# A change to a kernel

A Trainium2 kernel in raw Bass. Each change is traced through the code before it is run; then its result is given, and at the end why.

## The inputs

The reference program's inputs, by name, type and shape:

~~~text
L0_attn_x: float32 [2, 1024, 512]
L0_attn_Wq: float32 [512, 512]
L0_attn_Wk: float32 [512, 512]
L0_attn_Wv: float32 [512, 512]
L0_attn_Wg: float32 [512, 512]
L0_attn_Wo: float32 [512, 512]
L0_attn_gamma: float32 [512]
L0_attn_beta: float32 [512]
L0_ffn_base_w: float32 [512, 512]
L0_ffn_base_b: float32 [512]
L0_ffn_router_w: float32 [8, 512]
L0_ffn_router_b: float32 [8]
L0_ffn_lora_A: float32 [8, 512, 16]
L0_ffn_lora_B: float32 [8, 16, 512]
L1_attn_Wq: float32 [512, 512]
L1_attn_Wk: float32 [512, 512]
L1_attn_Wv: float32 [512, 512]
L1_attn_Wo: float32 [512, 512]
L1_attn_Wbeta: float32 [512, 16]
L1_attn_ln_w: float32 [16, 32]
L1_attn_ln_b: float32 [16, 32]
L1_attn_Wg1: float32 [512, 32]
L1_attn_Wg2: float32 [32, 512]
L1_attn_norm_w: float32 [512]
L1_ffn_gate_weight: float32 [16, 512]
L1_ffn_e_score_correction_bias: float32 [16]
L1_ffn_gate_proj: float32 [16, 352, 512]
L1_ffn_up_proj: float32 [16, 352, 512]
L1_ffn_down_proj: float32 [16, 512, 352]
L1_ffn_shared_gate_w: float32 [704, 512]
L1_ffn_shared_up_w: float32 [704, 512]
L1_ffn_shared_down_w: float32 [512, 704]
~~~

## The kernel

This version passes the check below. Parts that the changes do not touch are left out, as marked.

~~~python
from contextlib import ExitStack
import numpy as np
import concourse.bass as bass
from concourse import mybir
ALU = mybir.AluOpType
# ... lines 6 to 11 stand in the diff
B, L, D, H = 2, 1024, 512, 16
DH = D // H
KC = D // P
NT = L // P
HG = P // DH
SUB = 32
NSUB = P // SUB
EXPERTS, RANK = 8, 16
FULL_RATE = 256
TTT = 16
NCH = P // TTT
# ... lines 23 to 31 stand in the diff
    def __init__(self, nc, name, per):
        self.sem, self.per = nc.alloc_semaphore(name=name), per
    def now(self, i):
        return i * self.per + self.per
    def last(self, i):
        return i * self.per
    def part(self, i, k):
        return i * self.per + k
class Phase:
    def __init__(self, nc, name):
        self.nc, self.name, self.counters, self.stack = nc, name, [], ExitStack()
# ... lines 43 to 48 left out
    def sb(self, name, shape, dt=F32):
        return self.stack.enter_context(self.nc.sbuf_tensor(f"{self.name}_{name}", shape, dt))
    def sb2(self, name, shape, dt=F32):
# ... lines 52 to 55 left out
    def end(self):
        self.nc.clear_and_free_semaphores([s.sem for s in self.counters])
        self.nc.all_engine_barrier()
        self.stack.close()
def exact3(pe, out, hi, lo, whi, wlo, start=True, stop=True, n=KC):
    for c in range(n):
        pe.matmul(out, hi(c), whi(c), start=start and c == 0, stop=False, skip_group_check=True)
        pe.matmul(out, lo(c), whi(c), start=False, stop=False, skip_group_check=True)
        last = pe.matmul(out, hi(c), wlo(c), start=False, stop=stop and c == n - 1, skip_group_check=True)
    return last
def load_split(nc, name, parts, stage_cols=D * KC):
    stack = ExitStack()
    NSTAGE = 4 if stage_cols > D else 8
    stage = [stack.enter_context(nc.sbuf_tensor(f"{name}_stage{k}", [P, stage_cols], F32)) for k in range(NSTAGE)]
    landed = [nc.alloc_semaphore(name=f"{name}_landed{k}") for k in range(NSTAGE)]
    leading = nc.alloc_semaphore(name=f"{name}_leading")
    trailing = nc.alloc_semaphore(name=f"{name}_trailing")
# ... lines 73 to 75 left out
    with nc.Block() as block:
        @block.sync
        def _(sp):
            for n, (src, hi, lo) in enumerate(parts):
                if n >= NSTAGE:
                    sp.wait_ge(trailing, n - NSTAGE + 1)
                sp.dma_start(stage[n % NSTAGE][0:src.shape[0], 0:src.shape[1]], src).then_inc(landed[n % NSTAGE], 16)
        @block.scalar
        def _(act):
            for n, (src, hi, lo) in enumerate(parts):
                act.wait_ge(landed[n % NSTAGE], 16 * (n // NSTAGE + 1))
                nc.scalar.copy(hi, view(n, src, hi)).then_inc(leading, 1)
# ... lines 88 to 95 left out
    nc.clear_and_free_semaphores([*landed, leading, trailing])
    nc.all_engine_barrier()
    stack.close()
class Norm:
    def __init__(self, ph, name, b, eps):
        self.eps = eps
        self.st = ph.sb(f"{name}_st{b}", [P, 6])
        self.mv = ph.sb(f"{name}_mv{b}", [P, 2])
        self.w = ph.sb(f"{name}_w{b}", [P, 5])
        self.stat, self.mean, self.var, self.log, self.guess, self.n1, self.n2, self.rstd = (
            ph.counter(f"{name}_{n}{b}") for n in ("stat", "mean", "var", "log", "guess", "n1", "n2", "rstd"))
# ... lines 107 to 129 left out
class Chain:
    def __init__(self, nc, name):
        self.sem, self.count = nc.alloc_semaphore(name=name), 0
# ... lines 133 to 136 left out
class RowNorm:
    def __init__(self, nc, ph, name, eps):
        self.nc, self.eps = nc, eps
        self.st, self.mv, self.w = ph.sb(f"{name}_st", [P, 6]), ph.sb(f"{name}_mv", [P, 2]), ph.sb(f"{name}_w", [P, 5])
        self.chain, self.log = Chain(nc, f"{name}_chain"), Chain(nc, f"{name}_log")
        self.var, self.guess = nc.alloc_semaphore(name=f"{name}_var"), nc.alloc_semaphore(name=f"{name}_guess")
    def semaphores(self):
        return [self.chain.sem, self.log.sem, self.var, self.guess]
# ... lines 145 to 160 left out
def gated_recurrence(nc, K, bank, a):
    top = ExitStack()
    N = B * NT
# ... lines 164 to 168 left out
    ph = Phase(nc, "gla")
# ... lines 170 to 172 left out
    ident, cum, sel = ph.sb("ident", [P, P]), ph.sb("cum", [P, P]), ph.sb("sel", [P, NSUB + 1])
# ... lines 174 to 182 left out
    Shx, own = ph.sb("Shx", [P, NSUB, KC, HG, DH]), ph.sb("own", [P, HG])
# ... lines 184 to 198 left out
    with nc.Block() as block:
# ... lines 200 to 254 left out
        def _(act):
# ... lines 256 to 297 left out
            def turned(n):
# ... lines 299 to 365 left out
                nc.vector.tensor_tensor(xTl[n % 2][:], xT[n % 2][:], xTh[n % 2][:].bitcast(F32), ALU.subtract).then_inc(s["xl"], 1)
# ... lines 367 to 573 left out
def lora_and_projections(nc, K, bank, a):
    top = ExitStack()
# ... lines 576 to 582 left out
    ph = Phase(nc, "ffn")
    LOADS = 4
    bk = [bank[0:4], bank[4:8]]
    ident = ph.sb("ident", [P, P])
    base_b, router_b = ph.sb("base_b", [P, D]), ph.sb("router_b", [P, EXPERTS])
    order = ph.sb("order", [P, EXPERTS])
# ... lines 589 to 591 left out
    xh, xl = ph.sb2("xh", [P, KC, P], F32R), ph.sb2("xl", [P, KC, P], F32R)
# ... lines 593 to 604 left out
    kk, own = ph.sb2("kk", [P, D]), ph.sb("own", [P, HG])
    def spread(dst, src):
# ... lines 607 to 620 left out
    consts = ph.counter("consts", 16 * 8)
# ... lines 622 to 626 left out
    with nc.Block() as block:
# ... lines 628 to 895 left out
        def _(pe):
# ... lines 897 to 900 left out
            def turned(b, src, dst, made):
# ... lines 902 to 971 left out
def ttt_recurrence(nc, K, bank, a):
    ST, NI = NCH, NT
    STEPS, FIRST = ST * NI, 4
    ph = Phase(nc, "ttt")
# ... lines 976 to 992 left out
    s = {n: nc.alloc_semaphore(name=f"ttt_{n}") for n in ("consts", "first", "keys0", "goals0", "zero", "still", "eps", "w2", "s0")}
# ... lines 994 to 1035 left out
    with nc.Block() as block:
        @block.sync
        def _(sp):
# ... lines 1039 to 1070 left out
            def store(i):
                for h in range(HALVES):
                    sp.wait_ge(done["qh"][h], ST * (i + 1))
                for b in range(B):
                    dst = rows("qh", i)[b * P:(b + 1) * P, :].rearrange("(n t) (j e) -> j t n e", t=TTT, j=HG)
# ... lines 1076 to 1334 left out
def attention_output(nc, K, bank, a, acc, xh, xl):
    N = B * NT
    ph = Phase(nc, "out")
    wf, wh, wl = ph.sb("w_raw", [P, KC, D]), ph.sb("w_hi", [P, KC, D], F32R), ph.sb("w_lo", [P, KC, D], F32R)
    tb, ob, xb = bank[0:2], bank[2:5], bank[5:7]
    ident, norm_w = ph.sb("ident", [P, P]), ph.sb("norm_w", [P, KC])
# ... lines 1341 to 1353 left out
    stored = nc.alloc_semaphore(name="out_stored")
# ... lines 1355 to 1358 left out
    def placed(v):
# ... lines 1360 to 1362 left out
    with nc.Block() as block:
# ... lines 1364 to 1405 left out
        def _(act):
# ... lines 1407 to 1420 left out
            def lead(n):
# ... lines 1422 to 1439 left out
            act.wait_ge(s["consts"], 16 * 4)
# ... lines 1441 to 1462 left out
        def _(dve):
# ... lines 1464 to 1466 left out
            def summed(n):
                dve.wait_ge(s["sq"], n + 1)
                nc.vector.tensor_reduce(w[n % 2][:, 1], heads_of(sq[n % 2][:]), AX, ALU.add).then_inc(s["s2"], 1)
            def gated(n):
# ... lines 1471 to 1480 left out
                nc.vector.tensor_tensor(by_place(og[n % 3][:]), placed(x[:]), placed(qg[n % 2][:]), ALU.add).then_inc(s["og"], 1)
            def summed_out(n):
                dve.wait_ge(s["so"], n + 1)
                nc.vector.tensor_reduce(w[n % 2][:, 3], heads_of(so[n % 2][:]), AX, ALU.add).then_inc(s["s3"], 1)
            def unit(n):
# ... lines 1486 to 1488 left out
            def trail(n):
# ... lines 1490 to 1504 left out
            def column_trail(n):
                dve.wait_ge(s["xh"], n + 1)
                nc.vector.tensor_tensor(xl[:, :, n * P:(n + 1) * P], xb[n % 2][:].rearrange("p (c t) -> p c t", c=KC),
                                        xh[:, :, n * P:(n + 1) * P].bitcast(F32), ALU.subtract).then_inc(s["xl"], 1)
            summed(0)
            gated(0)
            dve.wait_ge(s["consts"], 16 * 4)
# ... lines 1512 to 1533 left out
            dve.wait_ge(s["xl"], N)
        @block.tensor
        def _(pe):
            pe.wait_ge(s["consts"], 16 * 4)
            for n in range(N + 2):
# ... lines 1539 to 1545 left out
                if n >= 2:
                    pe.wait_ge(s["x3"], n - 1)
                    if n >= 4:
                        pe.wait_ge(s["xl"], n - 3)
# ... lines 1550 to 1552 left out
                if n < N:
# ... lines 1554 to 1556 left out
                    pe.matmul(ob[n % 3][:], ident[:], x2[n % LOADS][:], start=True, stop=False, skip_group_check=True)
                    if n == 0:
                        pe.wait_ge(s["wl"], KC)
                    pe.wait_ge(s["ol"], n + 1)
                    exact3(pe, ob[n % 3][:], lambda c: oh[n % 2][:, c, :], lambda c: ol[n % 2][:, c, :],
                           lambda c: wh[:, c, :], lambda c: wl[:, c, :], start=False).then_inc(s["o"], 1)
    nc.clear_and_free_semaphores([*s.values(), *rows_in, *x2_in, stored])
# ... lines 1564 to 1575 stand in the diff
        self.c1, self.c2 = ph.sb("c1", [P, N, MOE_E, MOE_E]), ph.sb("c2", [P, N // 2, MOE_E, MOE_E])
        self.rank, self.sel = ph.sb("rank", [P, N, MOE_E]), ph.sb("sel", [P, N, MOE_E])
# ... lines 1578 to 1589 stand in the diff
        self.dve.wait_ge(self.chain, self.count)
    def view(self, c, *dims):
        n = int(np.prod(dims))
        names = "abc"[:len(dims)]
        flat = c[:].rearrange("p n e f -> p (n e f)")[:, 0:n]
        return flat.rearrange("p (" + " ".join(names) + ") -> p " + " ".join(names), **dict(zip(names, dims)))
    def groups(self):
        nc, N = self.nc, B * NT
        self.dve.wait_ge(self.scored, 1)
# ... lines 1599 to 1604 left out
    def equal_before(self, vals, m, lower):
        shape, a1 = [P, B * NT, m, m], self.view(self.c1, B * NT, m * m)
# ... lines 1607 to 1609 left out
    def larger(self, vals, m):
        half = B * NT // 2
        shape, a1, a2 = [P, half, m, m], self.view(self.c1, B * NT, m * m), self.view(self.c2, half, m * m)
# ... lines 1613 to 1618 left out
        N = B * NT
# ... lines 1620 to 1630 left out
    def choice(self):
        self.ranks(MOE_E)
        self.nc.vector.tensor_scalar(self.sel[:], self.rank[:], TOP - 0.5, None, ALU.is_lt).then_inc(self.chosen, 1)
    def weights(self):
        nc, N, sc = self.nc, B * NT, self.sc
        self.dve.wait_ge(self.chosen, 1)
# ... lines 1637 to 1642 left out
    def counts(self):
        nc, N = self.nc, B * NT
        self.dve.wait_ge(self.counted, 2)
        nc.vector.tensor_copy(self.slot[:].rearrange("p n e -> p (n e)"), self.bank[6][:, 0:N * MOE_E]).then_inc(self.counts_read, 1)
        nc.vector.tensor_copy(self.each[:].rearrange("p n e -> p (n e)"), self.bank[7][:, 0:N * MOE_E]).then_inc(self.counts_read, 1)
    def earlier_tiles(self):
        nc, N = self.nc, B * NT
        self.dve.wait_ge(self.counts_read, 2)
        shape, low = [P, N, MOE_E, N], self.low16[:].rearrange("p (n m) -> p n m", n=N)
# ... lines 1652 to 1658 left out
    def slots(self):
        nc, N, NK = self.nc, B * NT, B * NT * P // SLOTS
# ... lines 1661 to 1667 left out
        self.link(nc.vector.tensor_reduce(self.base[:], self.c1[:, 0], AX, ALU.add))
        self.link(nc.vector.tensor_tensor(self.taken[:], self.taken[:], self.base[:], ALU.add))
        self.link(nc.vector.scalar_tensor_tensor(self.slot[:], self.base[:].unsqueeze(1).to_broadcast([P, N, MOE_E]), float(SLOTS), self.slot[:],
                                                 ALU.mult, ALU.add))
    def slots_of_tokens(self):
        nc, shape = self.nc, [P, B * NT, TOP, MOE_E]
        a1, a2 = self.view(self.c1, *shape[1:]), self.view(self.c2, *shape[1:])
# ... lines 1675 to 1682 stand in the diff
        self.link(nc.vector.tensor_tensor(a1, self.rank[:].unsqueeze(2).to_broadcast(shape),
                                          self.order[:, 0:TOP].unsqueeze(1).unsqueeze(3).to_broadcast(shape), ALU.is_equal))
        self.link(nc.vector.tensor_tensor(a2, a1, self.sc[:].unsqueeze(2).to_broadcast(shape), ALU.mult))
        self.link(nc.vector.tensor_reduce(self.w6[:], a2, AX, ALU.add))
    def rows_of_tiles(self):
        nc, a1, row, of_tile = self.nc, self.view(self.c1, TILES, MOE_E), self.row, self.of_tile
        self.link(nc.vector.tensor_tensor(a1, self.taken[:].unsqueeze(1).to_broadcast([P, TILES, MOE_E]),
                                          self.tiles[:].unsqueeze(2).to_broadcast([P, TILES, MOE_E]), ALU.is_le))
        self.link(nc.vector.tensor_reduce(of_tile[:], a1, AX, ALU.add))
        self.link(nc.vector.tensor_scalar(of_tile[:], of_tile[:], MOE_E - 1.0, None, ALU.min))
        self.link(nc.vector.memset(row[:, 0:2], 0.0))
        self.link(nc.vector.tensor_tensor(row[:, 2:], of_tile[:, 2:], of_tile[:, 0:TILES - 2], ALU.is_equal))
# ... lines 1695 to 1701 stand in the diff
    GU, DN = 2 * KC * MOE_I, 3 * D
    guf, guh, gul = ph.sb("guf", [P, GU]), ph.sb("guh", [P, 2, KC, MOE_I], F32R), ph.sb("gul", [P, 2, KC, MOE_I], F32R)
    dnf, dnh, dnl = ph.sb("dnf", [P, DN]), ph.sb("dnh", [P, 3, D], F32R), ph.sb("dnl", [P, 3, D], F32R)
    ih, il = ph.sb("ih", [P, 3, TB], F32R), ph.sb("il", [P, 3, TB], F32R)
# ... lines 1706 to 1722 stand in the diff
            with sp.Fori(1, NS + 1) as i:
                sp.wait_ge(s["gul"].sem, s["gul"].last(i))
                sp.wait_ge(s["guh"].sem, s["guh"].last(i))
                sp.dma_start(guf[:], a["GU"][bass.ds((i + (MOE_E - 1)) * P, P), :]).then_inc(s["gu_in"].sem, 16)
# ... lines 1727 to 1744 stand in the diff
                for c, (at_, m) in enumerate(ICH):
                    yield k, blk, c, at_, m
                    k += 1
        @block.scalar
# ... lines 1749 to 1773 stand in the diff
                nc.scalar.copy(logits[:, blk * TB:(blk + 1) * TB], bank[blk][0:MOE_E, :]).then_inc(logits_out, 1)
# ... lines 1775 to 1783 stand in the diff
                for n in range(blk * TB // P, (blk + 1) * TB // P):
                    if n == N - 2 and i < NS:
                        trail_of_weights(i + 1)
                    dve.wait_ge(s["dn"].sem, s["dn"].part(i, n + 1))
                    dve.wait_ge(s["acc"].sem, s["acc"].part(i, n + 1 - N))
                    nc.vector.tensor_tensor(acc[:, n], bank[6 + n % 2][:], acc[:, n], ALU.add).then_inc(s["acc"].sem, 1)
            def trail_of_weights(i):
                dve.wait_ge(s["guh"].sem, s["guh"].now(i))
                nc.vector.tensor_tensor(gul[:].rearrange("p a c n -> p (a c n)"), guf[:],
                                        guh[:].bitcast(F32).rearrange("p a c n -> p (a c n)"), ALU.subtract).then_inc(s["gul"].sem, 1)
# ... lines 1794 to 1800 stand in the diff
                    nc.vector.tensor_tensor(il[0:m, c], sil[k % 2][0:m], ih[0:m, c].bitcast(F32), ALU.subtract).then_inc(s["il"].sem, 1)
                    if k == 1:
                        dve.wait_ge(s["dnh"].sem, s["dnh"].now(i))
                        nc.vector.tensor_tensor(dnl[:].rearrange("p c n -> p (c n)"), dnf[:],
                                                dnh[:].bitcast(F32).rearrange("p c n -> p (c n)"), ALU.subtract).then_inc(s["dnl"].sem, 1)
                    if blk == NB - 1 and c == 2:
                        add(i, blk)
                    if k in beside:
                        beside[k]()
            dve.wait_ge(gate_in, 16)
            flat = "p c e -> p (c e)"
            nc.vector.tensor_copy(gh[:].rearrange(flat), gf[:]).then_inc(lead, 1)
# ... lines 1813 to 1819 stand in the diff
                2: lambda: routing.equal_before(routing.sfc[:], MOE_E, routing.low16),
                3: lambda: routing.larger(routing.sfc[:], MOE_E),
                4: routing.choice,
                5: routing.counts,
                6: routing.earlier_tiles,
                7: routing.place_in_expert,
# ... lines 1826 to 1837 stand in the diff
                pe.wait_ge(s["dnl"].sem, s["dnl"].now(i))
                pe.wait_ge(s["il"].sem, s["il"].part(i, len(ICH) * (blk + 1)))
                for n in range(blk * TB // P, (blk + 1) * TB // P):
                    pe.wait_ge(s["acc"].sem, s["acc"].part(i, n - 1))
                    t = slice(n * P - blk * TB, (n + 1) * P - blk * TB)
                    for q, (o, m) in enumerate(ICH):
                        last = exact3(pe, bank[6 + n % 2][:], lambda _: ih[0:m, q, t], lambda _: il[0:m, q, t],
                                      lambda _: dnh[0:m, q, :], lambda _: dnl[0:m, q, :], start=(q == 0), stop=(q == 2), n=1)
                    last.then_inc(s["dn"].sem, 1)
# ... lines 1847 to 1862 stand in the diff
                for k, m in ((6, before), (7, ones)):
                    pe.matmul(bank[k][:, 0:N * MOE_E], m[:], routing.sel[:].rearrange("p n e -> p (n e)"), start=True, stop=True).then_inc(routing.counted, 1)
                pe.wait_ge(routing.counts_read, 2)
            pe.wait_ge(trail, 1)
# ... lines 1867 to 1886 stand in the diff
    ph = Phase(nc, "routed")
    GU, DN, NR = 2 * KC * MOE_I, 3 * D, (MOE_E + NS) * P
    guf, dnf = ph.sb2("guf", [P, GU]), ph.sb2("dnf", [P, DN])
    guh, gul = ph.sb2("guh", [P, 2, KC, MOE_I], F32R), ph.sb2("gul", [P, 2, KC, MOE_I], F32R)
    dnh, dnl = ph.sb2("dnh", [P, 3, D], F32R), ph.sb2("dnl", [P, 3, D], F32R)
    x, xh, xl = ph.sb2("x", [P, 2, D]), ph.sb2("xh", [P, KC, SLOTS], F32R), ph.sb2("xl", [P, KC, SLOTS], F32R)
    ih, il = ph.sb2("ih", [P, 3, SLOTS], F32R), ph.sb2("il", [P, 3, SLOTS], F32R)
    sil = ph.sb2("sil", [P, SLOTS])
    y = ph.sb2("y", [P, 2, D])
    zero, ident = ph.sb("zero", [P, DN]), ph.sb("ident", [P, P])
# ... lines 1897 to 1901 left out
    x_in, gu_in, dn_in, y_out = ([nc.alloc_semaphore(name=f"routed_{n}{q}") for q in range(2)] for n in ("x_in", "gu_in", "dn_in", "y_out"))
    asked, consts, zeroed = (nc.alloc_semaphore(name=f"routed_{n}") for n in ("asked", "consts", "zeroed"))
    with nc.Block() as block:
        @block.sync
        def _(sp):
            sp.dma_start(ident[:], K["ident"]).then_inc(consts, 16)
        @block.gpsimd
        def _(pool):
            ph.credit(pool)
            def tokens(q):
                for h in range(2):
                    nc.gpsimd.indirect_dma_start(x[q][:, h], None, a["x3"], bass.IndirectOffsetOnAxis(ap=xi[q][:, h:h + 1], axis=0)).then_inc(x_in[q], 16)
            def weights(dst, src, q, landed):
                nc.gpsimd.indirect_dma_start(dst[q][:], None, a[src], bass.IndirectOffsetOnAxis(ap=wi[q][:], axis=0),
                                             bounds_check=NR - 1, oob_is_err=False).then_inc(landed[q], 16)
            def products(q):
                for h in range(2):
                    nc.gpsimd.indirect_dma_start(a["y"], bass.IndirectOffsetOnAxis(ap=yi[q][:, h:h + 1], axis=0), y[q][:, h], None,
                                                 bounds_check=B * L * TOP - 1, oob_is_err=False).then_inc(y_out[q], 16)
# ... lines 1921 to 1928 left out
            with pool.Fori(1, PAIRS + 1) as i:
                for r in range(2):
# ... lines 1931 to 1933 left out
                    pool.wait_ge(s["gul"].sem, s["gul"].part(i, r + 1))
# ... lines 1935 to 1948 left out
        def _(act):
# ... lines 1950 to 1955 left out
            nc.scalar.copy(guh[0][:].rearrange("p a c n -> p (a c n)"), guf[0][:]).then_inc(s["guh"].sem, 1)
            act.wait_ge(s["turned"].sem, s["turned"].part(1, 1))
            turned_lead(0, s["xh"].sem)
            with act.Fori(1, PAIRS + 1) as i:
                for r in range(2):
# ... lines 1961 to 1963 left out
                    nc.scalar.copy(guh[q][:].rearrange("p a c n -> p (a c n)"), guf[q][:]).then_inc(s["guh"].sem, 1)
                    for c, (o, m) in enumerate(ICH):
                        act.wait_ge(s["gu"].sem, s["gu"].part(i, 3 * r + c + 1))
                        act.wait_ge(s["il"].sem, s["il"].part(i, 3 * r + c - 1))
                        nc.scalar.activation(sil[(3 * r + c) % 2][0:m], gu_bank[c][0:m, 0:SLOTS], ACT.Silu).then_inc(s["sil"].sem, 1)
                        if c == 0:
                            act.wait_ge(dn_in[r], 16 * i)
                            act.wait_ge(s["dn"].sem, s["dn"].part(i, 2 * r))
                            nc.scalar.copy(dnh[r][:].rearrange("p c n -> p (c n)"), dnf[r][:]).then_inc(s["dnh"].sem, 1)
                        act.wait_ge(s["prod"].sem, s["prod"].part(i, 3 * r + c + 1))
                        nc.scalar.copy(ih[r][0:m, c], sil[(3 * r + c) % 2][0:m]).then_inc(s["ih"].sem, 1)
                    act.wait_ge(s["turned"].sem, s["turned"].part(i, r + 2))
                    turned_lead(q, s["xh"].sem)
                    act.wait_ge(y_out[r], 32 * i)
                    for h in range(2):
                        act.wait_ge(s["dn"].sem, s["dn"].part(i, 2 * r + h + 1))
                        nc.scalar.copy(y[r][:, h], y_bank[h][:]).then_inc(s["y"].sem, 1)
        @block.vector
        def _(dve):
# ... lines 1983 to 1988 left out
            for q in range(2):
                nc.vector.tensor_copy(xi[q][:], x_row[:, :, q]).then_inc(zeroed, 1)
                nc.vector.tensor_copy(wi[q][:], expert_row[:, q:q + 1]).then_inc(zeroed, 1)
                nc.vector.tensor_copy(yi[q][:], y_row[:, :, 0]).then_inc(zeroed, 1)
            nc.vector.memset(zero[:], 0.0).then_inc(zeroed, 1)
            dve.wait_ge(zeroed, 7)
            for dst in (dnh[1], dnl[1], ih[1], il[1]):
                nc.vector.tensor_copy(dst[:].rearrange("p c n -> p (c n)"), zero[:, 0:3 * dst.shape[2]]).then_inc(zeroed, 1)
            for q in range(2):
                nc.vector.tensor_copy(y[q][:].rearrange("p h d -> p (h d)"), zero[:, 0:2 * D]).then_inc(zeroed, 1)
            dve.wait_ge(s["guh"].sem, s["guh"].part(1, 1))
            nc.vector.tensor_tensor(gul[0][:].rearrange("p a c n -> p (a c n)"), guf[0][:],
                                    guh[0][:].bitcast(F32).rearrange("p a c n -> p (a c n)"), ALU.subtract).then_inc(s["gul"].sem, 1)
            dve.wait_ge(s["xh"].sem, s["xh"].part(1, 1))
            turned_trail(0, s["xl"].sem)
            with dve.Fori(1, PAIRS + 1) as i:
                for r in range(2):
                    q = 1 - r
                    dve.wait_ge(s["turned"].sem, s["turned"].part(i, r + 1))
                    dve.wait_ge(s["guh"].sem, s["guh"].part(i, r + 1))
# ... lines 2009 to 2013 left out
                    dve.wait_ge(s["guh"].sem, s["guh"].part(i, r + 2))
                    nc.vector.tensor_tensor(gul[q][:].rearrange("p a c n -> p (a c n)"), guf[q][:],
                                            guh[q][:].bitcast(F32).rearrange("p a c n -> p (a c n)"), ALU.subtract).then_inc(s["gul"].sem, 1)
                    for c, (o, m) in enumerate(ICH):
                        k = (3 * r + c) % 2
                        dve.wait_ge(s["sil"].sem, s["sil"].part(i, 3 * r + c + 1))
                        nc.vector.tensor_tensor(sil[k][0:m], sil[k][0:m], gu_bank[c][0:m, SLOTS:], ALU.mult).then_inc(s["prod"].sem, 1)
# ... lines 2021 to 2026 left out
                    dve.wait_ge(s["xh"].sem, s["xh"].part(i, r + 2))
                    turned_trail(q, s["xl"].sem)
        @block.tensor
        def _(pe):
            def turn(q):
# ... lines 2032 to 2035 left out
                last.then_inc(s["turned"].sem, 1)
            pe.wait_ge(consts, 16)
# ... lines 2038 to 2040 left out
            with pe.Fori(1, PAIRS + 1) as i:
                for r in range(2):
                    q = 1 - r
                    pe.wait_ge(s["gul"].sem, s["gul"].part(i, r + 1))
                    pe.wait_ge(s["xl"].sem, s["xl"].part(i, r + 1))
                    for c, (o, m) in enumerate(ICH):
                        pe.wait_ge(s["prod"].sem, s["prod"].part(i, 3 * r + c - 2))
# ... lines 2048 to 2062 left out
    nc.clear_and_free_semaphores([*x_in, *gu_in, *dn_in, *y_out, asked, consts, zeroed])
    ph.end()
def last_stage(nc, a, acc, w6):
    N = B * NT
    ph = Phase(nc, "last")
# ... lines 2068 to 2070 left out
    added, stats, aggr, root, negated, centred, inv, done, stored = (
        nc.alloc_semaphore(name=f"last_{n}") for n in ("added", "stats", "aggr", "root", "negated", "centred", "inv", "done", "stored"))
    y_in = [nc.alloc_semaphore(name=f"last_y_in{k}") for k in range(4)]
    with nc.Block() as block:
        @block.sync
        def _(sp):
            rows = a["y"].rearrange("(n p j) d -> n p (j d)", p=P, j=TOP)
            for n in range(N):
                if n >= 4:
                    sp.wait_ge(added, ((n - 4) // 2 + 1) * 2 * TOP)
                sp.dma_start(y[n % 4][:].rearrange("p j d -> p (j d)"), rows[n]).then_inc(y_in[n % 4], 16)
        @block.vector
        def _(dve):
# ... lines 2084 to 2087 left out
            for m in range(N // 2):
                for j in range(TOP):
                    for n in (2 * m, 2 * m + 1):
                        if j == 0:
                            dve.wait_ge(y_in[n % 4], 16 * (n // 4 + 1))
                        else:
                            dve.wait_ge(added, 2 * (m * TOP + j) - 1 + n % 2)
                        nc.vector.scalar_tensor_tensor(acc[:, n], y[n % 4][:, j], w6[:, n, j:j + 1], acc[:, n], ALU.mult, ALU.add).then_inc(added, 1)
                for n in (2 * m, 2 * m + 1):
                    dve.wait_ge(added, 2 * (m + 1) * TOP - 1 + n % 2)
                    nc.vector.bn_stats(st[:, n], acc[:, n]).then_inc(stats, 1)
# ... lines 2099 to 2105 left out
        def _(act):
# ... lines 2107 to 2112 left out
            def normed(m):
                for n in (2 * m, 2 * m + 1):
                    act.wait_ge(negated, n + 1)
                    nc.scalar.activation(acc[:, n], acc[:, n], ACT.Identity, bias=less[:, n:n + 1]).then_inc(centred, 1)
                act.wait_ge(inv, m + 1)
                for n in (2 * m, 2 * m + 1):
                    act.wait_ge(centred, n + 1)
                    nc.scalar.activation(acc[:, n], acc[:, n], ACT.Copy, scale=rs[:, 1, n:n + 1]).then_inc(done, 1)
# ... lines 2121 to 2126 left out
        def _(pool):
            for n in range(N):
                i, b = n // B, n % B
                pool.wait_ge(done, n + 1)
                pool.dma_start(a["out"][b, i * P:(i + 1) * P, :], acc[:, n]).then_inc(stored, 16)
            pool.wait_ge(stored, 16 * N)
    ph.stack.close()
def shape_constants():
    N = B * NT
    tok = np.arange(P)
    sub, mid = tok // SUB, (tok // SUB) * SUB + SUB // 2 - 1
    src, dst = tok[:, None], tok[None, :]
# ... lines 2139 to 2143 left out
    return {
# ... lines 2145 to 2147 left out
        "causal": tok[:, None] % SUB <= np.arange(SUB)[None, :],
        "tri": ((tok[:, None] // TTT) % HG == tok[None, :HG * TTT] // TTT) & (tok[:, None] % TTT <= tok[None, :HG * TTT] % TTT),
        "seq": tok[:, None] // (HG * TTT) == np.arange(2)[None, :],
        "low4": np.broadcast_to(np.tri(MOE_G, k=-1).reshape(1, -1), (P, MOE_G ** 2)),
        "low16": np.broadcast_to(np.tri(MOE_E, k=-1).reshape(1, -1), (P, MOE_E ** 2)),
        "own": tok[:, None] // DH == np.arange(HG)[None, :],
# ... lines 2154 to 2165 stand in the diff
    return np.ascontiguousarray(w.reshape(n, P, -1).transpose(1, 0, 2).reshape(P, -1))
def layout(x):
    x = {k: np.asarray(v) for k, v in x.items()}
    tok = x["L0_attn_x"].reshape(B, NT, P, D).transpose(1, 0, 2, 3)
    a = {"x": tok.reshape(-1, D)}
    a["xT"] = tok.reshape(NT, B, P, KC, P).transpose(0, 1, 4, 3, 2).reshape(-1, D)
# ... lines 2172 to 2201 left out
    a = {k: np.ascontiguousarray(v) for k, v in a.items()}
    a.update({k: np.ascontiguousarray(v.astype(np.float32)) for k, v in shape_constants().items()})
    return a
def build(nc, a, out):
    N = B * L
    for name, cols in (("x1", D), ("x2", D), ("q3", D), ("qs", HG * D), ("ks", HG * D), ("te", H * (DH + 1)), ("sg", D), ("qh", D),
# ... lines 2208 to 2214 stand in the diff
        bank = [ctx.enter_context(nc.psum_tensor(f"bank{k}", [P, D], F32)) for k in range(8)]
        gated_recurrence(nc, a, bank, a)
        lora_and_projections(nc, a, bank, a)
        ttt_recurrence(nc, a, bank, a)
        top, columns = ExitStack(), ExitStack()
# ... lines 2220 to 2233 stand in the diff
        top.close()
def kernel(**inputs):
    import concourse.bacc as bacc
    from concourse.bass_utils import run_bass_kernel_spmd
    nc = bacc.Bacc("TRN2", target_bir_lowering=False, num_devices=1)
    arrays = layout(inputs)
# ... lines 2240 to 2244 left out
~~~

## The check

Each version is built for the chip and then run in the instruction-level simulator with its race detector on. The run must end, and the outputs must be finite and agree with the reference within bounds. A version can fail by a data race, a semaphore race, a deadlock, NaN or inf, wrong values, a read of memory that it has not written, or a refusal by the build. The simulator fills memory that was never written with NaN and refuses most reads of bytes that still belong to an earlier tile. The race detector takes semaphore waits and drains, with what follows from them, as order. Queue order serves between TensorE's matmuls and transposes, except in the row-tile case below; on another engine it does not order a compute instruction's write after an earlier compute instruction's read, whatever the distance. It also counts as data races, when nothing orders them, two engines on one PSUM bank and 32-partition quadrant, reads included; two matmuls from different row tiles of one tiling mode into one bank and quadrant; and two Pool instructions in which different Q7 cores both read or both write the same 16 partitions, the cores being counted from each operand's start partition. A wait on an engine's compute instruction covers its earlier compute instructions. Most reads of SBUF or PSUM bytes last written under another tensor's name are refused, padding included.

## Change 1, to the kernel above

~~~diff
--- before.py
+++ after.py
@@ -6,6 +6,7 @@
 ACT = mybir.ActivationFunctionType
 F32 = mybir.dt.float32
 F32R = mybir.dt.float32r
+BF16 = mybir.dt.bfloat16
 U32 = mybir.dt.uint32
 AX = mybir.AxisListType.X
 P = 128
@@ -23,9 +24,12 @@
 MOE_E, MOE_I, MOE_G, TOP = 16, 352, 4, 6
 NS = 2
 SLOTS = 2 * P
+ROUND = float(3 << 22)
 FULL = (B * L * TOP + MOE_E * (SLOTS - 1)) // SLOTS
 PAIRS = (FULL + 2) // 2
 TILES = 2 * PAIRS + 2
+HIGH = P // 2
+CODES, OWN = 5, 2
 NOWHERE = 1 << 16
 ICH = [(0, 128), (128, 128), (256, 96)]
 class Counter:
@@ -1564,12 +1568,12 @@
     nc.all_engine_barrier()
     ph.stack.close()
 class Routing:
-    def __init__(self, nc, ph, dve, bank, w6, slot6, expert_row):
+    def __init__(self, nc, ph, dve, bank, w6, expert_row):
         N = B * NT
-        self.nc, self.dve, self.bank, self.w6, self.slot6, self.expert_row = nc, dve, bank, w6, slot6, expert_row
+        self.nc, self.dve, self.bank, self.w6, self.expert_row = nc, dve, bank, w6, expert_row
         self.bias = ph.sb("bias", [P, MOE_E])
         self.low4, self.low16 = ph.sb("low4", [P, 16]), ph.sb("low16", [P, MOE_E * MOE_E])
-        self.order, self.token = ph.sb("order", [P, EXPERTS]), ph.sb("token", [P, 1])
+        self.order, self.token = ph.sb("order", [P, EXPERTS]), ph.sb("token", [P, 2])
         self.filled, self.tiles = ph.sb("filled", [P, N * P // SLOTS]), ph.sb("tiles", [P, TILES])
         self.sc, self.sfc = ph.sb("sc", [P, N, MOE_E]), ph.sb("sfc", [P, N, MOE_E])
         self.pairs, self.gs = ph.sb("pairs", [P, N * MOE_G, 6]), ph.sb("gs", [P, N, MOE_G])
@@ -1578,12 +1582,24 @@
         self.tot, self.inv = ph.sb("tot", [P, N]), ph.sb("inv", [P, N])
         self.each, self.slot = ph.sb("each", [P, N, MOE_E]), ph.sb("slot", [P, N, MOE_E])
         self.load, self.taken, self.base = ph.sb("load", [P, MOE_E]), ph.sb("taken", [P, MOE_E]), ph.sb("base", [P, MOE_E])
-        self.slot_f, self.of_tile, self.row = ph.sb("slot_f", [P, N, TOP]), ph.sb("of_tile", [P, TILES]), ph.sb("row", [P, TILES])
-        self.scored, self.chain, self.chosen, self.counted, self.counts_read, self.placed = (
-            nc.alloc_semaphore(name=f"route_{n}") for n in ("scored", "chain", "chosen", "counted", "counts_read", "placed"))
+        self.slot_f, self.tile_f = (ph.sb(n, [P, N * TOP]) for n in ("slot_f", "tile_f"))
+        self.within, self.code = ph.sb("within", [P, SLOTS], BF16), ph.sb("code", [P, N * TOP])
+        flat1, flat2 = (c[:].rearrange("p n e f -> p (n e f)") for c in (self.c1, self.c2))
+        of_rows, own, codes, slots = TILES * MOE_E, TOP * HIGH, TOP * HIGH, TOP * SLOTS // 2
+        self.own_tile = [flat1[:, of_rows + k * own:of_rows + (k + 1) * own].rearrange("p (j t) -> p j t", j=TOP) for k in range(OWN)]
+        at = of_rows + OWN * own
+        self.tile_codes = [flat1[:, at + k * codes:at + (k + 1) * codes].bitcast(BF16).rearrange("p (j v t) -> p j v t", j=TOP, v=2)
+                           for k in range(CODES)]
+        self.own_slot = [flat2[:, k * slots:(k + 1) * slots].bitcast(BF16).rearrange("p (j t) -> p j t", j=TOP) for k in range(OWN)]
+        rest = flat2[:, OWN * slots:]
+        self.table = rest[:, 0:SLOTS]
+        self.block, self.spread = (rest[:, SLOTS + k * P:SLOTS + (k + 1) * P].rearrange("p (h t) -> p h t", h=2) for k in range(2))
+        self.of_tile, self.row = ph.sb("of_tile", [P, TILES]), ph.sb("row", [P, TILES])
+        self.scored, self.chain, self.chosen, self.counted, self.counts_read, self.placed, self.coded, self.listed, self.owned, self.slotted = (
+            nc.alloc_semaphore(name=f"route_{n}") for n in ("scored", "chain", "chosen", "counted", "counts_read", "placed", "coded", "listed", "owned", "slotted"))
         self.count = 0
     def semaphores(self):
-        return [self.scored, self.chain, self.chosen, self.counted, self.counts_read, self.placed]
+        return [self.scored, self.chain, self.chosen, self.counted, self.counts_read, self.placed, self.coded, self.listed, self.owned, self.slotted]
     def link(self, ins):
         self.count += 1
         ins.then_inc(self.chain, 1)
@@ -1675,8 +1691,26 @@
         self.link(nc.vector.tensor_tensor(a1, self.rank[:].unsqueeze(2).to_broadcast(shape),
                                           self.order[:, 0:TOP].unsqueeze(1).unsqueeze(3).to_broadcast(shape), ALU.is_equal))
         self.link(nc.vector.tensor_tensor(a2, a1, self.slot[:].unsqueeze(2).to_broadcast(shape), ALU.mult))
-        self.link(nc.vector.tensor_reduce(self.slot_f[:], a2, AX, ALU.add))
-        nc.vector.tensor_copy(self.slot6[:], self.slot_f[:]).then_inc(self.placed, 1)
+        self.link(nc.vector.tensor_reduce(self.slot_f[:].rearrange("p (n j) -> p n j", j=TOP), a2, AX, ALU.add))
+        self.whole(self.tile_f[:], self.slot_f[:], SLOTS)
+        nc.vector.scalar_tensor_tensor(self.slot_f[:], self.tile_f[:], -float(SLOTS), self.slot_f[:], ALU.mult, ALU.add).then_inc(self.placed, 1)
+    def whole(self, out, x, d):
+        nc = self.nc
+        self.link(nc.vector.tensor_scalar(out, x, 1.0 / d, -(d - 1) / (2.0 * d), ALU.mult, ALU.add))
+        self.link(nc.vector.tensor_scalar(out, out, ROUND, None, ALU.add))
+        self.link(nc.vector.tensor_scalar(out, out, -ROUND, None, ALU.add))
+    def rows_of_choices(self, blocks):
+        nc, shape = self.nc, [P, TOP, HIGH]
+        for n in blocks:
+            if n >= OWN:
+                self.dve.wait_ge(self.coded, 2 * (n - OWN + 1))
+            nc.vector.tensor_tensor(self.own_tile[n % OWN], self.tiles[:, 0:HIGH].unsqueeze(1).to_broadcast(shape),
+                                    self.tile_f[:, n * TOP:(n + 1) * TOP].unsqueeze(2).to_broadcast(shape), ALU.is_equal).then_inc(self.owned, 1)
+            if n >= OWN:
+                self.dve.wait_ge(self.listed, n - OWN + 1)
+            for j in range(TOP):
+                last = nc.vector.tensor_scalar(self.own_slot[n % OWN][:, j], self.within[:], self.slot_f[:, n * TOP + j:n * TOP + j + 1], None, ALU.is_equal)
+            last.then_inc(self.slotted, 1)
     def weights_of_tokens(self):
         nc, shape = self.nc, [P, B * NT, TOP, MOE_E]
         a1, a2 = self.view(self.c1, *shape[1:]), self.view(self.c2, *shape[1:])
@@ -1695,7 +1729,7 @@
         self.link(nc.vector.tensor_scalar(row[:], row[:], float(NOWHERE), self.token[:, 0:1], ALU.mult, ALU.add))
         self.link(nc.vector.scalar_tensor_tensor(row[:], of_tile[:], float(P), row[:], ALU.mult, ALU.add))
         self.link(nc.vector.tensor_copy(self.expert_row[:], row[:]))
-def shared_experts(nc, K, bank, a, acc, w6, slot6, x_row, y_row, expert_row, xh, xl):
+def shared_experts(nc, K, bank, a, acc, w6, x_row, y_row, expert_row, xh, xl):
     N, NB = B * NT, 4
     TB = N * P // NB
     ph = Phase(nc, "moe")
@@ -1706,17 +1740,19 @@
     sil = ph.sb2("sil", [P, TB])
     gh, gl, gf = ph.sb("gh", [P, KC, MOE_E], F32R), ph.sb("gl", [P, KC, MOE_E], F32R), ph.sb("gf", [P, KC * MOE_E])
     before, ones = ph.sb("before", [P, P]), ph.sb("ones", [P, P])
-    ident, pair, table = ph.sb("ident", [P, P]), ph.sb("pair", [P, N, TOP, 2]), ph.sb("table", [TILES, SLOTS, 2])
+    ident = ph.sb("ident", [P, P])
     NH = 3 * NB
     s = {n: ph.counter(n, per) for n, per in
          [("gu_in", 16), ("dn_in", 16), ("guh", 1), ("gul", 1), ("dnh", 1), ("dnl", 1), ("gu", NH), ("sil", NH), ("prod", NH),
           ("ih", NH), ("il", NH), ("dn", N), ("acc", N)]}
-    gate_in, consts, freed, lead, trail, logits_made, logits_out, logits_turned, given, listed, turned, rows_made = (
-        nc.alloc_semaphore(name=f"slots_{n}") for n in
-        ("gate_in", "consts", "freed", "lead", "trail", "logits_made", "logits_out", "logits_turned", "given", "listed", "turned", "rows_made"))
+    names = ("gate_in", "consts", "lead", "trail", "logits_made", "logits_out", "logits_turned", "copied", "turned", "rows_made")
+    gate_in, consts, lead, trail, logits_made, logits_out, logits_turned, copied, turned, rows_made = (
+        nc.alloc_semaphore(name=f"slots_{n}") for n in names)
     with nc.Block() as block:
-        routing = Routing(nc, ph, nc.vector, bank, w6, slot6, expert_row)
+        routing = Routing(nc, ph, nc.vector, bank, w6, expert_row)
         logits = routing.view(routing.c1, N * P)[0:MOE_E]
+        table, unit, spread = routing.table, routing.block, routing.spread
+        list_bank, turned_bank = bank[4], bank[5]
         @block.sync
         def _(sp):
             sp.dma_start(gf[:], a["gate_w"]).then_inc(gate_in, 16)
@@ -1727,18 +1763,18 @@
                 sp.wait_ge(s["dnl"].sem, s["dnl"].last(i))
                 sp.wait_ge(s["dnh"].sem, s["dnh"].last(i))
                 sp.dma_start(dnf[:], a["DN"][bass.ds((i + (MOE_E - 1)) * P, P), :]).then_inc(s["dn_in"].sem, 16)
-            sp.wait_ge(given, 16 * N * TOP)
-            sp.dma_start(table[:].rearrange("t s k -> t (s k)"), a["slots"].rearrange("(t s) k -> t (s k)", s=SLOTS)).then_inc(listed, 16)
         @block.gpsimd
         def _(pool):
             ph.credit(pool)
-            pool.wait_ge(freed, 16)
-            pool.wait_ge(consts, 16 * 11)
-            pool.wait_ge(routing.placed, 1)
+            pool.wait_ge(consts, 16 * 12)
             for n in range(N):
-                for j in range(TOP):
-                    nc.gpsimd.indirect_dma_start(a["slots"], bass.IndirectOffsetOnAxis(ap=slot6[:, n, j:j + 1], axis=0), pair[:, n, j], None).then_inc(given, 16)
-            pool.wait_ge(given, 16 * N * TOP)
+                shape, codes = [P, TOP, HIGH], routing.tile_codes[n % CODES]
+                pool.wait_ge(routing.owned, n + 1)
+                if n >= CODES:
+                    pool.wait_ge(routing.listed, n - CODES + 1)
+                for k, value in enumerate((routing.token[:, 1:2].to_broadcast([P, TOP]), routing.code[:, n * TOP:(n + 1) * TOP])):
+                    nc.gpsimd.tensor_tensor(codes[:, :, k], routing.own_tile[n % OWN], value.unsqueeze(2).to_broadcast(shape),
+                                            ALU.mult).then_inc(routing.coded, 1)
         def hidden():
             k = 0
             for blk in range(NB):
@@ -1749,25 +1785,29 @@
         def _(act):
             for dst, src in ((ident, K["ident"]), (routing.bias, a["gate_b"]), (routing.low4, K["low4"]),
                              (routing.low16, K["low16"]), (before, K["before"]), (ones, K["ones"]), (routing.order, K["order"]),
-                             (routing.token, K["token"]), (routing.filled, K["filled"]), (routing.tiles, K["tiles"])):
+                             (routing.token, K["token"]), (routing.filled, K["filled"]), (routing.tiles, K["tiles"]),
+                             (routing.table, K["within"]), (routing.code, K["code"])):
                 act.dma_start(dst[:], src).then_inc(consts, 16)
-            act.dma_start(pair[:].rearrange("p n j k -> p (n j k)"), K["pair"]).then_inc(consts, 16)
-            act.dma_start(a["slots"], K["free"]).then_inc(freed, 16)
             def lead_of_weights(i):
                 act.wait_ge(s["gu_in"].sem, s["gu_in"].now(i))
                 act.wait_ge(s["gu"].sem, s["gu"].part(i, 0))
                 nc.scalar.copy(guh[:].rearrange("p a c n -> p (a c n)"), guf[:]).then_inc(s["guh"].sem, 1)
-            def expert(i):
+            def copy_table():
+                act.wait_ge(routing.listed, N)
+                nc.scalar.copy(table, list_bank[:, 0:SLOTS]).then_inc(copied, 1)
+            def expert(i, beside):
                 for k, blk, c, o, m in hidden():
                     act.wait_ge(s["gu"].sem, s["gu"].part(i, k + 1))
                     act.wait_ge(s["il"].sem, s["il"].part(i, k - 1))
-                    nc.scalar.activation(sil[k % 2][0:m], bank[2 * (k % 3)][0:m, :], ACT.Silu).then_inc(s["sil"].sem, 1)
+                    nc.scalar.activation(sil[k % 2][0:m], bank[2 * (k % 2)][0:m, :], ACT.Silu).then_inc(s["sil"].sem, 1)
                     act.wait_ge(s["prod"].sem, s["prod"].part(i, k + 1))
                     act.wait_ge(s["dn"].sem, s["dn"].part(i, blk * TB // P))
                     nc.scalar.copy(ih[0:m, c], sil[k % 2][0:m]).then_inc(s["ih"].sem, 1)
                     if k == 1:
                         act.wait_ge(s["dn_in"].sem, s["dn_in"].now(i))
                         nc.scalar.copy(dnh[:].rearrange("p c n -> p (c n)"), dnf[:]).then_inc(s["dnh"].sem, 1)
+                    if k in beside:
+                        beside[k]()
             lead_of_weights(1)
             for blk in range(NB):
                 act.wait_ge(logits_made, blk + 1)
@@ -1775,9 +1815,9 @@
             act.wait_ge(logits_turned, 1)
             nc.scalar.activation(routing.sc[:].rearrange("p n e -> p (n e)"), bank[4][:, 0:N * MOE_E], ACT.Sigmoid).then_inc(routing.scored, 1)
             nc.scalar.preload_act_table_set("silu_and_others")
-            expert(1)
+            expert(1, {})
             lead_of_weights(2)
-            expert(2)
+            expert(2, {10: copy_table})
         @block.vector
         def _(dve):
             def add(i, blk):
@@ -1794,7 +1834,7 @@
             def expert(i, beside):
                 for k, blk, c, o, m in hidden():
                     dve.wait_ge(s["sil"].sem, s["sil"].part(i, k + 1))
-                    nc.vector.tensor_tensor(sil[k % 2][0:m], sil[k % 2][0:m], bank[2 * (k % 3) + 1][0:m, :], ALU.mult).then_inc(s["prod"].sem, 1)
+                    nc.vector.tensor_tensor(sil[k % 2][0:m], sil[k % 2][0:m], bank[2 * (k % 2) + 1][0:m, :], ALU.mult).then_inc(s["prod"].sem, 1)
                     if blk and c == 0:
                         add(i, blk - 1)
                     dve.wait_ge(s["ih"].sem, s["ih"].part(i, k + 1))
@@ -1813,7 +1853,8 @@
             dve.wait_ge(lead, 1)
             nc.vector.tensor_tensor(gl[:].rearrange(flat), gf[:], gh[:].bitcast(F32).rearrange(flat), ALU.subtract).then_inc(trail, 1)
             trail_of_weights(1)
-            dve.wait_ge(consts, 16 * 11)
+            dve.wait_ge(consts, 16 * 12)
+            routing.link(nc.vector.tensor_copy(routing.within[:], routing.table))
             expert(1, {
                 0: routing.groups,
                 1: routing.group_choice,
@@ -1826,12 +1867,25 @@
                 8: routing.slots,
                 9: routing.slots_of_tokens,
             })
-            expert(2, {0: routing.weights, 1: routing.weights_of_tokens, 3: routing.rows_of_tiles})
+            expert(2, {
+                0: routing.weights,
+                1: routing.weights_of_tokens,
+                **{k: lambda k=k: routing.rows_of_choices(range(2 * k - 4, 2 * k - 2)) for k in range(2, 10)},
+                10: routing.rows_of_tiles,
+            })
+            for dst, value, m in ((x_row, 0, TILES - HIGH), (y_row, NOWHERE, TILES - HIGH)):
+                nc.vector.memset(dst[:, :, HIGH + (dst is y_row):], value).then_inc(rows_made, 1)
             nc.vector.memset(y_row[:, :, 0:1], NOWHERE).then_inc(rows_made, 1)
-            dve.wait_ge(turned, 2)
-            nc.vector.tensor_copy(x_row[:], bank[0][:, 0:2 * TILES].rearrange("p (h t) -> p h t", h=2)).then_inc(rows_made, 1)
-            nc.vector.tensor_copy(y_row[:, :, 1:], bank[1][:, 0:2 * TILES].rearrange("p (h t) -> p h t", h=2)).then_inc(rows_made, 1)
-            dve.wait_ge(rows_made, 3)
+            dve.wait_ge(turned, 1)
+            token, code = (turned_bank[:, 0:2 * P].rearrange("p (h k t) -> p h k t", h=2, k=2)[:, :, k] for k in range(2))
+            routing.whole(unit, code, TOP)
+            routing.link(nc.vector.scalar_tensor_tensor(spread, unit, float(P), token, ALU.mult, ALU.add))
+            nc.vector.tensor_scalar(x_row[:, :, 0:HIGH], spread, -1.0, 0.0, ALU.add, ALU.max).then_inc(rows_made, 1)
+            routing.link(nc.vector.scalar_tensor_tensor(unit, unit, -float(TOP), code, ALU.mult, ALU.add))
+            routing.link(nc.vector.scalar_tensor_tensor(unit, spread, float(TOP), unit, ALU.mult, ALU.add))
+            routing.link(nc.vector.tensor_scalar(spread, token, 0.5, float(NOWHERE), ALU.is_lt, ALU.mult))
+            nc.vector.scalar_tensor_tensor(y_row[:, :, 1:HIGH + 1], unit, -float(TOP), spread, ALU.add, ALU.add).then_inc(rows_made, 1)
+            dve.wait_ge(rows_made, 5)
         @block.tensor
         def _(pe):
             def down(i, blk):
@@ -1847,16 +1901,29 @@
             def expert(i, beside):
                 pe.wait_ge(s["gul"].sem, s["gul"].now(i))
                 for k, blk, c, o, m in hidden():
-                    pe.wait_ge(s["prod"].sem, s["prod"].part(i, k - 2))
+                    pe.wait_ge(s["prod"].sem, s["prod"].part(i, k - 1))
                     for u in range(2):
-                        last = exact3(pe, bank[2 * (k % 3) + u][0:m, :], lambda q: guh[:, u, q, o:o + m], lambda q: gul[:, u, q, o:o + m],
+                        last = exact3(pe, bank[2 * (k % 2) + u][0:m, :], lambda q: guh[:, u, q, o:o + m], lambda q: gul[:, u, q, o:o + m],
                                       lambda q: xh[:, q, blk * TB:(blk + 1) * TB], lambda q: xl[:, q, blk * TB:(blk + 1) * TB])
                     last.then_inc(s["gu"].sem, 1)
+                    if k in beside:
+                        beside[k]()
                     if blk and c == 0:
-                        if blk - 1 in beside:
-                            beside[blk - 1]()
                         down(i, blk - 1)
                 down(i, NB - 1)
+            def list_slots(blocks):
+                for n in blocks:
+                    pe.wait_ge(routing.slotted, n + 1)
+                    pe.wait_ge(routing.coded, 2 * n + 2)
+                    for j in range(TOP):
+                        last = pe.matmul(list_bank[:, 0:SLOTS], routing.tile_codes[n % CODES][:, j].rearrange("p v t -> p (v t)"),
+                                         routing.own_slot[n % OWN][:, j], start=(n + j == 0), stop=(n * TOP + j == N * TOP - 1), skip_group_check=True)
+                    last.then_inc(routing.listed, 1)
+            def turn_table():
+                pe.wait_ge(copied, 1)
+                for h in range(2):
+                    last = pe.transpose(turned_bank[:, h * P:(h + 1) * P], table[:, h * P:(h + 1) * P], ident[:])
+                last.then_inc(turned, 1)
             def counts():
                 pe.wait_ge(routing.chosen, 1)
                 pe.wait_ge(s["acc"].sem, s["acc"].part(1, N // NB))
@@ -1867,20 +1934,15 @@
             for blk in range(NB):
                 exact3(pe, bank[blk][0:MOE_E, :], lambda c: gh[:, c, :], lambda c: gl[:, c, :], lambda c: xh[:, c, blk * TB:(blk + 1) * TB],
                        lambda c: xl[:, c, blk * TB:(blk + 1) * TB]).then_inc(logits_made, 1)
-            pe.wait_ge(consts, 16 * 11)
+            pe.wait_ge(consts, 16 * 12)
             pe.wait_ge(logits_out, NB)
             for n in range(N):
                 last = pe.transpose(bank[4][:, n * MOE_E:(n + 1) * MOE_E], logits[:, n * P:(n + 1) * P], ident[0:MOE_E, 0:MOE_E])
             last.then_inc(logits_turned, 1)
             pe.wait_ge(routing.scored, 1)
-            expert(1, {1: counts})
-            expert(2, {})
-            pe.wait_ge(listed, 16)
-            for k in range(2):
-                for h in range(2):
-                    last = pe.transpose(bank[k][:, h * TILES:(h + 1) * TILES], table[:, h * P:(h + 1) * P, k], ident[0:TILES, 0:TILES])
-                last.then_inc(turned, 1)
-    nc.clear_and_free_semaphores([gate_in, consts, freed, lead, trail, logits_made, logits_out, logits_turned, given, listed, turned, rows_made,
+            expert(1, {6: counts})
+            expert(2, {11: turn_table, **{k: lambda k=k: list_slots(range(2 * k - 6, 2 * k - 4)) for k in range(3, 11)}})
+    nc.clear_and_free_semaphores([gate_in, consts, lead, trail, logits_made, logits_out, logits_turned, copied, turned, rows_made,
                                   *routing.semaphores()])
     ph.end()
 def routed_experts(nc, K, bank, a, x_row, y_row, expert_row):
@@ -2154,12 +2216,11 @@
         "order": np.broadcast_to(np.arange(EXPERTS), (P, EXPERTS)),
         "before": src < dst,
         "ones": np.ones((P, P)),
-        "token": tok[:, None],
+        "token": np.stack([tok, tok + 1], 1),
         "filled": np.broadcast_to(np.arange(B * L // SLOTS) * SLOTS, (P, B * L // SLOTS)),
         "tiles": np.broadcast_to(np.arange(TILES), (P, TILES)),
-        "pair": np.stack(np.broadcast_arrays((np.arange(N)[None, :] * P + tok[:, None])[:, :, None],
-                                             ((np.arange(N)[None, :] * P + tok[:, None]) * TOP)[:, :, None] + np.arange(TOP)), 3).reshape(P, -1),
-        "free": np.stack(np.broadcast_arrays(0, NOWHERE + np.arange(TILES * SLOTS)), 1),
+        "within": np.broadcast_to(np.arange(SLOTS), (P, SLOTS)),
+        "code": np.broadcast_to(np.arange(N * TOP), (P, N * TOP)),
     }
 def by_feature(w):
     n = w.shape[0] // P
@@ -2208,7 +2269,6 @@
                        ("x3", D)):
         a[name] = nc.dram_tensor(f"mid_{name}", (N, cols), F32).ap()
     a["kk"] = nc.dram_tensor("mid_kk", (B * NT * HG * TTT, NCH * P), F32).ap()
-    a["slots"] = nc.dram_tensor("mid_slots", (TILES * SLOTS, 2), F32).ap()
     a["y"] = nc.dram_tensor("mid_y", (N * TOP, D), F32).ap()
     a["out"] = out
     with ExitStack() as ctx:
@@ -2220,14 +2280,13 @@
         NB = N // P
         acc = top.enter_context(nc.sbuf_tensor("moe_acc", [P, NB, D], F32))
         w6 = top.enter_context(nc.sbuf_tensor("moe_w6", [P, NB, TOP], F32))
-        slot6 = top.enter_context(nc.sbuf_tensor("moe_slot6", [P, NB, TOP], U32))
         x_row = top.enter_context(nc.sbuf_tensor("moe_x_row", [P, 2, TILES], U32))
         y_row = top.enter_context(nc.sbuf_tensor("moe_y_row", [P, 2, TILES + 1], U32))
         expert_row = top.enter_context(nc.sbuf_tensor("moe_expert_row", [P, TILES], U32))
         xh = columns.enter_context(nc.sbuf_tensor("cols_hi", [P, KC, N], F32R))
         xl = columns.enter_context(nc.sbuf_tensor("cols_lo", [P, KC, N], F32R))
         attention_output(nc, a, bank, a, acc, xh, xl)
-        shared_experts(nc, a, bank, a, acc, w6, slot6, x_row, y_row, expert_row, xh, xl)
+        shared_experts(nc, a, bank, a, acc, w6, x_row, y_row, expert_row, xh, xl)
         columns.close()
         routed_experts(nc, a, bank, a, x_row, y_row, expert_row)
         last_stage(nc, a, acc, w6)
~~~

### Trace

1. The diff, hunk by hunk.
 - BF16, ROUND = 3·2^22, HIGH = 64, CODES = 5, OWN = 2 are added.
 - `Routing`: slot6 goes; token becomes [P,2]; tile_f, within, code are added; own_tile and tile_codes are views of c1, own_slot, table, block, spread views of c2; semaphores coded, listed, owned, slotted.
 - `slots_of_tokens` ends in `whole` and a remainder; `rows_of_choices` is new.
 - `shared_experts`: pair, table, freed, given, and the DRAM slot list go; consts counts 12 loads.
 - Pool: indirect DMAs give way to `tensor_tensor` products.
 - ACT: hidden banks 0..3; `copy_table` at k = 10.
 - DVE: rows_of_choices in expert 2; a new tail building x_row, y_row.
 - PE: `part(i, k - 1)`, `list_slots`, `turn_table`, counts at 6.
 - Constants and signatures follow.

2. Sizes. N = 16, FULL = (2·1024·6 + 16·255)//256 = 16368//256 = 63, PAIRS = 32, TILES = 66. c1 is 16·16·16 = 4096 floats. of_rows = 66·16 = 1056, own = 384, codes = 384. 1056 + 768 + 5·384 = 3744, within 4096. c2 is 2048: slots = 768 each, rest starts 1536, 512 floats: table 256, block 128, spread 128, total 512 exactly. A tile code slot of 384 floats is 768 bf16 = 6·2·64; own_slot 768 floats is 1536 bf16 = 6·256. All fit.

3. Does an early load of `routing.table` survive? It is a view of c2 [1792:2048]... precisely 1536 to 1792. `K["within"]` lands there; DVE copies it to within after consts reaches 192, and that copy is linked. c2 is used afterwards by `larger`, on DVE, whose `link` waits after each increment. The first writers of c2 therefore follow. `link` ends with `self.dve.wait_ge(self.chain, self.count)`. Closed. Are c1 views harmed by logits? logits uses c1[0:16, 0:2048]; transposes finish before scored; groups waits scored.

4. The consts list: ten old plus table and code make 12, so 192; the three waits all say 16·12. `routing.code[:]` gets K["code"] [P,96]; `routing.table` sliced by `dst[:]` is an AP of 256 columns and "within" is [P,256]. Token [P,2] matches np.stack. `self.token[:, 0:1]` still gives tok. Value 1 is tok + 1, at most 128, exact in bf16; code at most 95, exact.

5. `whole`: slot up to 16895; slot/256 − 255/512 lies within ±0.498 of the integer. Adding 3·2^22 = 12582912 lies in [2^23, 2^24), spacing 1, so rounding yields floor; each stage is a separate instruction writing fp32. x/256 is exact. For TOP = 6, code/6 − 5/12 has margin 1/12, adequate.

6. Who orders tile_f and slot_f for rows_of_choices? tile_f was linked. slot_f's last writer increments placed, which `rows_of_choices` does not wait on as printed. Pool no longer waits on placed either. Does any later DVE wait cover it? In expert 1 after beside[9], DVE continues with k = 10: waits on sil, ih. These are ACT events; do they follow the DVE instruction? ACT's `ih` copy waits `prod` part(k+1), where prod of k = 10 is issued after the placed instruction on DVE; the rule that a wait on an engine's compute instruction covers its earlier compute instructions makes prod completion cover placed. DVE then waits ih of k = 10. Moreover in expert 2, weights links wait on chain. So ordered.

7. rows_of_choices at k = 2: range(0,2); k = 9: range(14,16). All 16 blocks. own_tile[0], [1] are written on c1 [1056:1824]. Before that, weights_of_tokens at k = 1 used c1 through a1 with 16·6·16 = 1536 floats and a2 likewise in c2; all linked. The reads by reduce of a2 are linked, so own_slot on c2 follows. Good. The four block/CODES regions were used by DVE too; Pool waits owned.

8. Reuse. Block 2: DVE waits coded ≥ 2·(2 − 2 + 1) = 2, so Pool's block 0 reads of own_tile[0] finished. own_slot[0] waits listed ≥ 1, so PE's block 0 finished. Last n = 15: coded ≥ 28, listed ≥ 14. Pool: tile_codes[n % 5] for n = 5 waits listed ≥ 1; n = 15 waits listed ≥ 11. PE: slotted n+1, coded 2n+2. Both Pool products share a slot at v = 0 and 1; core partitions are disjoint per core. Reads and writes all start at partition 0, so each core handles its own 16.
 Are the increments races? Each of owned, slotted, coded, listed has one engine incrementing in queue order.

9. Deadlock by schedule. DVE beside[k] runs after ih(k) and il(k) of expert 2; block 2k−4 and 2k−3. PE list_slots at k: blocks 2k−6, 2k−5, after gu(k). At PE k = 3: blocks 0, 1, needing DVE beside[2]. DVE beside[2] needs gu(2), sil(2), ih(2), of which gu(2) is issued earlier on PE. At DVE k = 3: blocks 2, 3 wait coded 2 and 4, listed 1 and 2: from PE k = 3's list_slots after gu(3). DVE first processes k = 3, requiring gu(3), available. Does DVE need something later on PE? At k = 3, blk = 1, c = 0: DVE `add(i, 0)` before beside[3] waits dn, made by PE `down(i, 0)`, which runs after beside[3] on PE (list_slots blocks 0, 1): needs DVE beside[2], earlier in DVE order. Fine. PE k = 6: list blocks 6, 7 needing DVE beside[5], then down(1). DVE k = 6: add(1) then beside[6]: blocks 8, 9 need listed 7, 8, given at PE k = 6. No cycle. DVE k = 5: blocks 6, 7 need listed 5, 6: PE k = 5 lists 4, 5. Good.
 The `blk == NB - 1 and c == 2` add at k = 11 needs down(3), after PE beside[11] turn_table, which needs copied: ACT at k = 10 waits listed 16: PE k = 10 lists 14, 15: needs DVE beside[9]. ACT's copy_table sits after ih(10). The gu matmuls of PE k = 10 wait for prod part(i, 9) only. Fine; PE k = 11 needs prod part(i, 10), from DVE k = 9 (indexed zero, count 10). Fine.
 Does PE waiting at gu delay ACT? PE k = 3 waits on DVE beside[2], which follows il(2); no dependence on gu(4).

10. PE reuse of hidden banks: bank 2(k%2), +1. k waits prod ≥ k − 1, meaning items 0..k−2 done, exactly the former users; prod implies sil read since DVE waited sil. Across experts, part(2, −1) covers items through expert 1's k = 10: for k = 0 banks 0, 1 last used by k = 10; right. k = 1 waits part(2,0), through k = 11. In expert 1, k = 0, banks 0..3 had logits; PE waits logits_out and scored. Bank 4: sigmoid read done before scored; list_bank is bank 4, first written in expert 2. Bank 5 is free. Bank 6/7 counts.

11. counts at k = 6 in expert 1: PE waits chosen, from DVE beside[4], and acc part(1, 4): adds of blk 0, issued by DVE at k = 3. counts now runs before down(1). down(0) ran at k = 3. The counts wait acc 4 covers bank 6/7 reads. `counts_read 2` comes from DVE beside[5], after gu(5). Before beside[5], no add beyond blk 0. Good. Then DVE k = 6: add(1) awaits down(1), after counts. Fine. down's own wait acc part(n − 1).

12. Matmul operands: tile_codes [:, j] as "p v t -> p (v t)", 128 contiguous columns of bf16, moving 256 bf16, output 256 fp32 on bank 4, partitions 0..127. Start only at n + j = 0, stop at j == ... `n * TOP + j == 95`. Row v·64 + t holds token (v = 0) or code (v = 1). Each slot has one contributor, so sums are exact. Is low precision refused? Output is fp32 PSUM; inputs plain bf16. DVE is_equal to bf16 outputs carry no accumulation. Only tiles 0..63 are listed: HIGH = 64; used tiles at most FULL = 63. Good.

13. Tail. turned_bank[:, h·P + r], r = k·64 + t; view "p (h k t)" gives token [p,h,t]. whole(unit, code, 6) gives the block; spread = 128·block + token. x = max(spread − 1, 0). Unit becomes code − 6·block = j; then 6·spread + j − 6 = 6·(128·n + tok) + j. An empty slot yields −6 + 65536+..., code 0, token 0: −6 + NOWHERE = 65530, above the bound 12287. Out of bounds, skipped.
 `spread` is rewritten by is_lt/mult after the x_row instruction reads it: x_row's tensor_scalar increments rows_made, unlinked. Two links between them wait on later chain increments, and a wait on an engine's compute instruction covers its earlier compute instructions. Closed. The last instruction reads unit and spread, linked. `code` and `spread` are passed whole with 3-D shapes matching [P,2,64]; each instruction has at most one PSUM input, `token` or `code`. Good.

14. rows_of_tiles at k = 10: c1 [0:1056] through a1, disjoint from own_tile. table is PSUM copied to c2 1536.. by ACT: last DVE access was weights_of_tokens' a2, 1536 floats, ending exactly before; earlier `larger` links precede. ACT orders through listed. unit/spread writes are after turned, and c2 tail bytes differ from table.

15. memsets: x_row columns 64..65, y_row 65..66, `dst is y_row` = 1; U32 value. rows_made: 2 + 1 + 1 + 1 = 5. Width: x_row [.., 66], y_row 67. All written. y_row column 0 by memset.

16. Bank 5 reads by DVE while PE runs down(3) on banks 6/7: distinct banks. ACT copy_table reads bank 4 after listed 16; PE's transposes write bank 5. No collision. The transpose is fp32 with fp32 identity.

17. Pool wait on consts and the clear: coded's final 32 is awaited by PE. placed has no waiter, yet it is cleared after the Block's end; `chosen` and others are awaited. Does a semaphore with no waiter race its clear? The block's end and its barrier, which come between the increment and the clear, are not printed. Likely closed. slot_f's dtype and pool space: slot6, pair (768 B) and table (2 KiB) go; tile_f, code, within (512 B) arrive, so space falls.

18. Weighing: the riskiest new access is own_slot and tile_codes reuse, closed by `self.dve.wait_ge(self.listed, n - OWN + 1)` and `pool.wait_ge(routing.listed, n - CODES + 1)`. The unwaited placed closes by the chain links in weights. No fault is left standing; the forecast is a pass, with residual doubt in builder checks on bf16 views and Pool outputs.

Verdict before the run: it passes the check (chance of passing: 77 in 100).

### Result

The version passed the check. It also gave the right result on a Trainium2 chip.

## Why change 1 passed

A near version produced NaN or inf:

~~~text
NonfiniteError: mid_y has 92160 nan elements, 23.4375%
~~~

From that version to this one:

~~~diff
--- before.py
+++ after.py
@@ -25,5 +25,5 @@
 NS = 2
 SLOTS = 2 * P
-ROUND = float(1 << 23)
+ROUND = float(3 << 22)
 FULL = (B * L * TOP + MOE_E * (SLOTS - 1)) // SLOTS
 PAIRS = (FULL + 2) // 2
~~~

The easiest place to break is the floor in `whole`. `tensor_scalar(out, out, ROUND, None, ALU.add)` must round to an integer, and the value added can be negative. Slot 0 gives −255/512 and code 0 gives −5/12.

With `ROUND = float(3 << 22)`, 12582912, every sum here stays between 2^23 and 2^24. There fp32 spacing is 1, so both round to 0. The arithmetic comes from the code plus the skill pages' statement that VectorE computes in FP32.

With `float(1 << 23)` a negative value drops the sum below 2^23, where spacing is 0.5. Slots 0 to 63 then give tile −0.5. No entry of `routing.tiles` equals that, so the pair leaves the list. Code 0 gives block −0.5, so `spread` is 64 too low and j becomes 3. Those rows of `y_row` point elsewhere.

Some rows of `a["y"]` are then never written, and `last_stage` reads simulator NaN: "mid_y has 92160 nan elements, 23.4375%". That share implies 393216 elements, which is 128·6·512, one `rows[n]` load. 92160/512 is 180 rows of its 768. Code 0 misdirects 128 rows of block 0 and lost tile 0 pairs likely account for the rest. The split, and that the load is block 0, are likely and were not run separately.

The trace in hindsight. Step 5 decided it: the sum "lies in [2^23, 2^24), spacing 1". It did not remark that the value before the add can be negative, which is why the near version's constant fails. Step 3 first places the table at "[1792:2048]"; it is 1536 to 1792, as the same sentence then says. Step 7's "four block/CODES regions" is wrong: `CODES, OWN = 5, 2` gives five. Step 14 calls a2 of `weights_of_tokens` the last DVE access; the `own_slot` writes of `rows_of_choices` come later, also below 1536, so its conclusion holds. Step 16 speaks of DVE reading bank 5 while PE runs down(3); DVE's `add` of the last block waits for down(3) before the tail starts, so the two never overlap. The other counts recompute. The run settles the doubt about bf16 views and Pool outputs for this build, and the chip run gave the right result. Step 17 rested on the unprinted end of the block for the clear of `placed`.

To carry over. When a change floors by adding and subtracting a large fp32 constant, check the smallest value fed in, negative ones included: the sum must stay where fp32 spacing is 1, which 2^23 does not ensure and 3·2^22 does here.
